# A change to a kernel

A Trainium2 kernel in Tile. Each change is traced through the code before it is run; then its result is given, and at the end why.

## The inputs

From the reference program:

~~~python
kernel_name = 'mk_xattn_seq_d4_seqx_r4_88f8f2'
~~~

The reference program's inputs, by name, type and shape:

~~~text
x: float32 [32, 128, 1024]
ctx_4096: float32 [32, 128, 1024]
mask_Bx1x4096_ff1: float32 [32, 1, 1024]
L0_xattn_W_in: float32 [384, 128]
L0_xattn_b_in: float32 [384]
L0_xattn_W_out: float32 [128, 128]
L0_xattn_b_out: float32 [128]
L1_xattn_Wq: float32 [1024, 1024]
L1_xattn_Aq: float32 [1024, 16]
L1_xattn_Bq: float32 [16, 1024]
L1_xattn_Wk: float32 [1024, 256]
L1_xattn_Ak: float32 [1024, 16]
L1_xattn_Bk: float32 [16, 256]
L1_xattn_Wv: float32 [1024, 256]
L1_xattn_Av: float32 [1024, 16]
L1_xattn_Bv: float32 [16, 256]
L1_xattn_Wo: float32 [1024, 1024]
L1_xattn_Ao: float32 [1024, 16]
L1_xattn_Bo: float32 [16, 1024]
L2_xattn_W_in: float32 [384, 128]
L2_xattn_b_in: float32 [384]
L2_xattn_W_out: float32 [128, 128]
L2_xattn_b_out: float32 [128]
L3_xattn_W1: float32 [6, 6]
L3_xattn_g1: float32 [6]
L3_xattn_b1: float32 [6]
L3_xattn_W2: float32 [3, 6]
L3_xattn_g2: float32 [3]
L3_xattn_b2: float32 [3]
L3_xattn_W3: float32 [1, 3]
L3_xattn_g3: float32 [1]
L3_xattn_b3: float32 [1]
~~~

## The kernel

This version passes the check below.

~~~python
import math
from contextlib import ExitStack
import concourse.bass as bass
import concourse.tile as tile
from concourse import mybir
from concourse.masks import make_identity
from concourse._compat import with_exitstack
F32 = mybir.dt.float32
U32 = mybir.dt.uint32
BF16 = mybir.dt.bfloat16
F16 = mybir.dt.float16
AF = mybir.ActivationFunctionType
ALU = mybir.AluOpType
AX = mybir.AxisListType
PSUM = bass.MemoryType.PSUM
DRAM = bass.MemoryType.DRAM
P = 128
B, C, T = 32, 128, 1024
NT = T // P
NH0, CH = 8, 64
DH0 = C // NH0
NCH = T // CH
NEG = -1000000000.0
EPS = 1e-05
NH1, NKV, HD = 32, 8, 32
KV = NKV * HD
R = 16
LORA = 2.0
KN = 30
KR = 32
TINY = 1e-20
LOWEST = -3.4028234663852886e38
CT = 2 * NT
NCK = B * NT // CT
CW = CT * KN
HALF_PI = math.pi / 2.0
def bcast(ap, axis, n):
    v = ap.unsqueeze(axis)
    shape = list(v.shape)
    shape[axis] = n
    return v.to_broadcast(shape)
@with_exitstack
def stacked_xattn_kernel(ctx: ExitStack, tc: tile.TileContext, io: dict, out: bass.AP):
    nc = tc.nc
    V, S, PE = nc.vector, nc.scalar, nc.tensor
    const = ctx.enter_context(tc.tile_pool(name="const", bufs=1))
    dram1 = ctx.enter_context(tc.tile_pool(name="dram1", bufs=1, space=DRAM))
    ident = const.tile([P, P], F32, name="ident")
    make_identity(nc, ident)
    eps_t = const.tile([P, 1], F32, name="eps_t")
    V.memset(eps_t, EPS)
    def small(name, n):
        t = const.tile([P, n], F32, name=name)
        nc.sync.dma_start(t, io[name].partition_broadcast(P))
        return t
    W1, g1, b1 = small("W1", 36), small("g1", 6), small("b1", 6)
    W2, g2, b2 = small("W2", 18), small("g2", 3), small("b2", 3)
    W3, g3, b3 = small("W3", 3), small("g3", 1), small("b3", 1)
    u1 = const.tile([P, 6, 3], F32, name="u1")
    ub = const.tile([P, 6], F32, name="ub")
    W1v = W1.rearrange("p (j i) -> p j i", i=6)
    V.tensor_reduce(ub, W1v[:, :, 3:6], AX.X, ALU.add)
    V.tensor_scalar(ub, ub, 1.0 / 3.0, None, ALU.mult)
    V.tensor_tensor(u1, W1v[:, :, 0:3], W1v[:, :, 3:6], ALU.add)
    V.tensor_tensor(u1, u1, bcast(ub, 2, 3), ALU.subtract)
    st1 = const.tile([P, 6, NCK, 6], F32, name="st1")
    NG = P // 4
    hl_d = dram1.tile([P, B, 2, NT * NG], BF16, name="hl_d")
    hi_d = dram1.tile([B * NT, KR, P], BF16, name="hi_d")
    co_d = dram1.tile([P, NCK, CW * 3], F32, name="co_d")
    att_d = dram1.tile([P, B * NT * KR], F32, name="att_d")
    x3_d = dram1.tile([P, B * NT * C], F32, name="x3_d")
    NKB, SW = T // P, 256
    w1_d = {n: dram1.tile([T // SW, P, NKB * SW], F32, name=f"w1_{n}") for n in "qo"}
    sa = ExitStack()
    l3 = sa.enter_context(tc.tile_pool(name="l3", bufs=1))
    kw = sa.enter_context(tc.tile_pool(name="kw", bufs=2))
    kq = sa.enter_context(tc.tile_pool(name="kq", bufs=1))
    w1p = sa.enter_context(tc.tile_pool(name="w1p", bufs=1))
    wts = sa.enter_context(tc.tile_pool(name="wts", bufs=1))
    wst = sa.enter_context(tc.tile_pool(name="wst", bufs=3))
    ins = sa.enter_context(tc.tile_pool(name="ins", bufs=1))
    act = sa.enter_context(tc.tile_pool(name="act", bufs=4))
    wk = sa.enter_context(tc.tile_pool(name="wk", bufs=1))
    tn = sa.enter_context(tc.tile_pool(name="tn", bufs=2))
    pd_ps = sa.enter_context(tc.tile_pool(name="pd_ps", bufs=2, space=PSUM))
    g_ps = sa.enter_context(tc.tile_pool(name="g_ps", bufs=1, space=PSUM))
    mm_ps = sa.enter_context(tc.tile_pool(name="mm_ps", bufs=2, space=PSUM))
    sc_ps = sa.enter_context(tc.tile_pool(name="sc_ps", bufs=2, space=PSUM))
    tr_ps = sa.enter_context(tc.tile_pool(name="tr_ps", bufs=1, space=PSUM))
    neg_one = l3.tile([P, 1], F32, name="neg_one")
    V.memset(neg_one, -1.0)
    ident16 = l3.tile([P, P], BF16, name="ident16")
    V.tensor_copy(ident16, ident)
    ones16 = l3.tile([P, P], BF16, name="ones16")
    V.memset(ones16, 1.0)
    xes = [l3.tile([P, NT, P], BF16, name=f"xe{i}") for i in range(2)]
    for xe in xes:
        V.memset(xe, 0.0)
    of_tile = l3.tile([3 * NT, NT], BF16, name="of_tile")
    with nc.allow_low_precision("0 and 1"):
        V.tensor_reduce(
            of_tile, ident[0 : 3 * NT, 0 : 3 * NT].rearrange("p (t i) -> p t i", i=3), AX.X, ALU.add
        )
    quad = l3.tile([P, 1], F32, name="quad")
    for q in range(4):
        V.memset(quad[32 * q : 32 * q + 32, :], 8.0 * q)
    cent = l3.tile([P, B * NT, 3], F32, name="cent")
    nc.sync.dma_start(cent, io["pts"].rearrange("(t p) i -> p t i", p=P))
    ctab = l3.tile([P, B, 3, 3, NT], BF16, name="ctab")
    rest = act.tile([P, B, 3, NT], F32, name="rest", tag="a4")
    V.tensor_copy(rest, cent.rearrange("p (b l) i -> p b i l", l=NT))
    for i in range(3):
        V.tensor_copy(ctab[:, :, :, i, :], rest)
        if i < 2:
            V.tensor_tensor(rest, rest, ctab[:, :, :, i, :], ALU.subtract)
    iota_p = l3.tile([P, 1], F32, name="iota_p")
    nc.gpsimd.iota(iota_p, pattern=[[0, 1]], base=0, channel_multiplier=1, allow_small_or_imprecise_dtypes=True)
    iota_l = l3.tile([P, NT, KN], BF16, name="iota_l")
    nc.gpsimd.iota(
        iota_l, pattern=[[1, NT], [0, KN]], base=0, channel_multiplier=0, allow_small_or_imprecise_dtypes=True
    )
    def work(tag):
        return w1p.tile([P, CW], F32, name=tag, tag=tag)
    def norms(b):
        p = ins.tile([P, T], F32, name="cx", bufs=2)
        nc.sync.dma_start(p, io["ctx"][b])
        sq = kq.tile([P, T], F32, name="sq")
        S.activation(sq, p, AF.Square)
        xx_ps = g_ps.tile([P, NT], F32, name="xx_ps", tag="g")
        for t in range(NT):
            PE.matmul(xx_ps[:, t : t + 1], sq[:, t * P : t * P + P], neg_one, start=True, stop=True)
        nxx = kw.tile([P, NT], F32, name="nxx")
        S.copy(nxx, xx_ps)
        rx = kq.tile([P, NT], F32, name="rx")
        S.activation(rx, xx_ps, AF.Copy, scale=0.5)
        xp = kq.tile([P, NT, 3], BF16, name="xp")
        for i in range(3):
            nc.gpsimd.tensor_copy(xp[:, :, i], rx)
            if i < 2:
                nc.gpsimd.tensor_tensor(rx, rx, xp[:, :, i], ALU.subtract)
        xt_ps = g_ps.tile([3 * NT, P], BF16, name="xt_ps", tag="g")
        PE.transpose(xt_ps, xp.rearrange("p t i -> p (t i)"), ident16)
        xr = kq.tile([3 * NT, P], BF16, name="xr")
        S.copy(xr, xt_ps)
        xe = xes[b % 2]
        nc.gpsimd.tensor_tensor(xe[0 : 3 * NT], bcast(xr, 1, NT), bcast(of_tile, 2, P), ALU.mult)
        return p, nxx, xe
    def topk(b, p, nxx, xe):
        idx = kw.tile([P, NT, KR], U32, name="idx")
        for t in range(NT):
            v = kw.tile([P, T], F32, name="v")
            for h in range(2):
                s = slice(512 * h, 512 * h + 512)
                pd = pd_ps.tile([P, 512], F32, name="pd")
                PE.matmul(pd, p[:, t * P : t * P + P], p[:, s], start=True, stop=False)
                PE.matmul(
                    pd, ones16, xe[:, 4 * h : 4 * h + 4, :].rearrange("p t n -> p (t n)"), start=False, stop=True
                )
                S.activation(v[:, s], pd, AF.Identity, bias=nxx[:, t : t + 1], scale=2.0)
            top = kw.tile([P, 8], F32, name="top")
            for r in range(KR // 8):
                ix = idx[:, t, 8 * r : 8 * r + 8]
                V.max(top, v)
                V.max_index(ix, top, v)
                if r < KR // 8 - 1:
                    V.match_replace(v, top, v, LOWEST)
            if t < NT - 1:
                yield
        n = slice(b * NT, (b + 1) * NT)
        ixt = kq.tile([P, NT, NG], U32, name="ixt")
        V.transpose(ixt.rearrange("p t g -> p (t g)"), idx.rearrange("p t k -> p (t k)"))
        u = kq.tile([P, NT, NG], U32, name="u")
        V.tensor_scalar(u, ixt, P - 1, None, ALU.bitwise_and)
        hl = kw.tile([P, 2, NT, NG], BF16, name="hl")
        V.tensor_copy(hl[:, 0], u)
        for q in range(4):
            h = slice(q * NG, q * NG + NG)
            nc.sync.dma_start(hi_d[n, :, h].rearrange("t k g -> k t g"), hl[h, 0])
        V.tensor_scalar(u, ixt, 7, None, ALU.logical_shift_right)
        V.tensor_scalar(hl[:, 1], u, quad, None, ALU.add)
        nc.sync.dma_start(hl_d[:, b], hl.rearrange("p e t g -> p e (t g)"))
        V.tensor_scalar(idx, idx, 7, None, ALU.logical_shift_right)
        lof = kw.tile([P, NT, KR], BF16, name="lof")
        V.tensor_copy(lof, idx)
        lofs[b] = lof
        yield
    lofs, cos = {}, {}
    def gather(b):
        H = KN // 2
        if b % 2 == 0:
            cos[b // 2] = kw.tile([P, CW, 3], F32, name="co")
        co = cos[b // 2]
        lof = lofs.pop(b)
        for t in range(NT):
            el = kw.tile([P, NT, KN], BF16, name="el")
            V.tensor_tensor(el, iota_l, bcast(lof[:, t, 0:KN], 1, NT), ALU.is_equal)
            for h in range(2):
                ks = slice(h * H, (h + 1) * H)
                oh = kw.tile([P, H, P], BF16, name="oh")
                nc.sync.dma_start(
                    oh.rearrange("p k n -> p (k n)"),
                    hi_d[b * NT + t, ks, :].rearrange("k n -> (k n)").partition_broadcast(P),
                )
                V.tensor_scalar(oh, oh, iota_p, None, ALU.is_equal)
                sel = kw.tile([P, H, 9, NT], F32, name="sel")
                for k0 in range(0, H, 5):
                    gps = g_ps.tile([P, 5, 9 * NT], F32, name="gps", tag="g")
                    for k in range(5):
                        PE.matmul(
                            gps[:, k, :],
                            oh[:, k0 + k, :],
                            ctab[:, b].rearrange("p i e l -> p (i e l)"),
                            start=True,
                            stop=True,
                        )
                    S.copy(sel[:, k0 : k0 + 5].rearrange("p k i l -> p k (i l)"), gps)
                a = sel.rearrange("p k (i e) l -> p (k i) e l", e=3)
                a0 = a[:, :, 0, :]
                G = nc.gpsimd
                G.tensor_tensor(a0, a0, a[:, :, 1, :], ALU.add)
                G.tensor_tensor(a0, a0, a[:, :, 2, :], ALU.add)
                a3 = a0.rearrange("p (k i) l -> p k i l", i=3)
                G.tensor_tensor(a3, a3, bcast(el[:, :, ks].rearrange("p l k -> p k l"), 2, 3), ALU.mult)
                G.tensor_tensor(a0[:, :, 0:4], a0[:, :, 0:4], a0[:, :, 4:8], ALU.add)
                G.tensor_tensor(a0[:, :, 0:2], a0[:, :, 0:2], a0[:, :, 2:4], ALU.add)
                c0 = ((b % 2) * NT + t) * KN + h * H
                G.tensor_tensor(
                    co[:, c0 : c0 + H, :].rearrange("p k i -> p (k i)"), a0[:, :, 0], a0[:, :, 1], ALU.add
                )
            yield
    def atan2(dst, y, x, signed_x):
        ay, q, t = work("ay"), work("q"), work("t")
        S.activation(ay, y, AF.Abs)
        if signed_x:
            ax = work("ax")
            S.activation(ax, x, AF.Abs)
        else:
            ax = x
        V.tensor_tensor(q, ax, ay, ALU.max)
        V.reciprocal(q, q)
        V.tensor_tensor(t, ax, ay, ALU.min)
        V.tensor_tensor(q, q, t, ALU.mult)
        S.activation(q, q, AF.Arctan)
        V.tensor_tensor(t, ay, ax, ALU.is_gt)
        V.tensor_scalar(t, t, -2.0, None, ALU.mult)
        V.scalar_tensor_tensor(q, t, 1.0, q, ALU.add, ALU.mult)
        V.scalar_tensor_tensor(q, t, -HALF_PI / 2.0, q, ALU.mult, ALU.add)
        if signed_x:
            V.tensor_scalar(t, x, 0.0, -2.0, ALU.is_lt, ALU.mult)
            V.scalar_tensor_tensor(q, t, 1.0, q, ALU.add, ALU.mult)
            V.scalar_tensor_tensor(q, t, -HALF_PI, q, ALU.mult, ALU.add)
        V.tensor_scalar(t, y, 0.0, -2.0, ALU.is_lt, ALU.mult)
        V.scalar_tensor_tensor(dst, t, 1.0, q, ALU.add, ALU.mult)
    def sph(c):
        cc = cos.pop(c)
        rel = []
        for i in range(3):
            d = work(f"r{i}")
            nc.gpsimd.tensor_tensor(
                d.rearrange("p (t k) -> p t k", k=KN),
                cc[:, :, i].rearrange("p (t k) -> p t k", k=KN),
                bcast(cent[:, c * CT : c * CT + CT, i], 2, KN),
                ALU.subtract,
            )
            rel.append(d)
        xr, yr, zr = rel
        s2, r2, w = work("s2"), work("rr"), work("w")
        S.activation(s2, xr, AF.Square)
        S.activation(w, yr, AF.Square)
        V.tensor_tensor(s2, s2, w, ALU.add)
        S.activation(w, zr, AF.Square)
        V.tensor_tensor(r2, s2, w, ALU.add)
        sxy = work("sxy")
        V.tensor_scalar(sxy, s2, TINY, None, ALU.max)
        S.activation(sxy, sxy, AF.Sqrt)
        V.tensor_scalar(w, r2, TINY, None, ALU.max)
        S.activation(cc[:, :, 0], w, AF.Sqrt)
        for y, x, q2 in ((zr, sxy, r2), (yr, xr, s2)):
            V.scalar_tensor_tensor(y, q2, TINY, y, ALU.is_ge, ALU.mult)
            V.scalar_tensor_tensor(x, q2, TINY, x, ALU.is_ge, ALU.mult)
            V.scalar_tensor_tensor(x, q2, TINY, x, ALU.is_lt, ALU.add)
        atan2(cc[:, :, 1], zr, sxy, False)
        atan2(cc[:, :, 2], yr, xr, True)
        for i in range(3):
            V.bn_stats(st1[:, i, c, :], cc[:, :, i])
            h = work(f"r{i}")
            nc.gpsimd.tensor_tensor(h, cc[:, :, (i + 1) % 3], cc[:, :, (i + 2) % 3], ALU.add)
            V.bn_stats(st1[:, 3 + i, c, :], h)
        nc.sync.dma_start(co_d[:, c], cc.rearrange("p n i -> p (n i)"))
    m_half = wts.tile([P, 1], F32, name="m_half")
    V.memset(m_half, -0.5)
    pm = wts.tile([P, 2], F32, name="pm")
    V.tensor_reduce(pm, ident.rearrange("p (g h d) -> p h g d", h=2, d=DH0), AX.XY, ALU.add)
    half = wts.tile([P, P], BF16, name="half")
    V.memset(half, 0.0)
    mkey = wts.tile([P, NCH // 2, CH], BF16, name="mkey")
    V.memset(mkey, 0.0)
    parts, left = [], NEG * math.sqrt(DH0)
    for i in range(3):
        m, e = math.frexp(left)
        parts.append(math.ldexp(float(int(m * 256)), e - 8))
        left -= parts[i]
    assert left == 0.0
    for d in range(2):
        hb = act.tile([P, 3, P], BF16, name=f"hb{d}", tag="a4")
        V.memset(hb, 0.0)
        for i in range(3):
            V.memset(hb[:, i, d * CH : d * CH + CH], parts[i])
            nc.sync.dma_start(half[3 * d + i : 3 * d + i + 1, :], hb[0:1, i, :])
    lw = {}
    for L in (0, 2):
        wi = wts.tile([P, 3 * C], F32, name=f"wi{L}")
        nc.sync.dma_start(wi, io[f"WiT{L}"])
        wo = wts.tile([P, C], F32, name=f"wo{L}")
        nc.sync.dma_start(wo, io[f"WoT{L}"])
        bi = wts.tile([P, 3], F32, name=f"bi{L}")
        nc.sync.dma_start(bi, io[f"bi{L}"])
        bk = wts.tile([P, 2], F32, name=f"bk{L}")
        V.tensor_scalar(bk, pm, bi[:, 1:2], None, ALU.mult)
        bo = wts.tile([P, 1], F32, name=f"bo{L}")
        nc.sync.dma_start(bo, io[f"bo{L}"])
        lw[L] = (wi, wo, bi, bk, bo)
    wkk = wts.tile([P, NKB, KV], F32, name="wkk")
    wv = wts.tile([P, NKB, KV], F32, name="wv")
    for nm, n in (("q", T), ("k", KV), ("v", KV), ("o", T)):
        at = act.tile([R, T], F32, name=f"at_{nm}", tag="a4")
        nc.sync.dma_start(at, io[f"A{nm}T"])
        bt = act.tile([R, n], F32, name=f"bt_{nm}", tag="a4")
        nc.sync.dma_start(bt, io[f"B{nm}"])
        for j in range(n // SW):
            c0 = j * SW
            w = {"k": wkk, "v": wv}.get(nm)
            if w is None:
                w = wst.tile([P, NKB, SW], F32, name="w1")
            nc.sync.dma_start(w, io[f"W{nm}"].rearrange("(k p) n -> p k n", p=P)[:, :, c0 : c0 + SW])
            for kb in range(NKB):
                ps = mm_ps.tile([P, SW], F32, name="lora_ps", tag="mm")
                PE.matmul(ps, at[:, kb * P : kb * P + P], bt[:, c0 : c0 + SW], start=True, stop=True)
                V.scalar_tensor_tensor(w[:, kb, :], ps, LORA, w[:, kb, :], ALU.mult, ALU.add)
            if nm in "qo":
                nc.sync.dma_start(w1_d[nm][j], w.rearrange("p k n -> p (k n)"))
    def w1_slice(nm, j):
        w = wst.tile([P, NKB, SW], F32, name="w1")
        nc.sync.dma_start(w.rearrange("p k n -> p (k n)"), w1_d[nm][j])
        return w
    vb = wts.tile([P, NCH, NH0 // 2, 2 * DH0 + 2], F32, name="vb")
    V.memset(vb, 0.0)
    for h in range(2):
        V.memset(vb[h * CH : h * CH + CH, :, :, 2 * DH0 + h : 2 * DH0 + h + 1], 1.0)
    vt = wts.tile([P, NKV, HD + 1], F32, name="vt")
    V.memset(vt, 1.0)
    def transposed(s4):
        ps = tr_ps.tile([P, 4, P], F32, name="tr", tag="tr")
        for j in range(4):
            PE.transpose(ps[:, j, :], s4[:, j * P : j * P + P], ident)
        return ps
    def weights_of(sps, nh, scale):
        n = sps.shape[2]
        mx = tn.tile([P, nh], F32, name="mx", tag=f"mx{nh}")
        V.tensor_reduce(mx, sps, AX.X, ALU.max)
        s = wk.tile([P, nh, n], F32, name="s", tag="s", bufs=2)
        V.tensor_tensor(s, sps, bcast(mx, 2, n), ALU.subtract)
        S.activation(s, s, AF.Exp, scale=scale)
        pt = wk.tile([P, 4, P], F32, name="pt", tag="pt", bufs=2)
        S.copy(pt, transposed(s.rearrange("p h k -> p (h k)")))
        return pt
    def chunk_attention(L, cx, mrow, mkey, xin):
        wi, wo, bi, bk, bo = lw[L]
        q = act.tile([P, T], F32, name="q", tag="a4")
        k = wk.tile([P, 2, T], F32, name="k")
        for h in range(2):
            s = slice(512 * h, 512 * h + 512)
            ps = mm_ps.tile([P, 512], F32, name="q_ps", tag="mm")
            PE.matmul(ps, wi[:, 0:C], cx[:, s], start=True, stop=True)
            S.activation(q[:, s], ps, AF.Identity, bias=bi[:, 0:1])
            ps = mm_ps.tile([P, 512], F32, name="k_ps", tag="mm")
            PE.matmul(ps, wi[:, C : 2 * C], cx[:, s], start=True, stop=True)
            for e in range(2):
                S.activation(k[:, e, s], ps, AF.Identity, bias=bk[:, e : e + 1], scale=pm[:, e : e + 1])
        yield
        wvh = wi[:, 2 * C : 3 * C].rearrange("p (g h d) -> p h g d", h=2, d=DH0)
        for g in range(2):
            ps = mm_ps.tile([P, NCH // 2, NH0 // 2, DH0], F32, name="v_ps", tag="mm")
            for j in range(NCH // 2):
                c0 = (g * (NCH // 2) + j) * CH
                for e in range(2):
                    PE.matmul(
                        ps[e * CH : e * CH + CH, j, :, :], cx[:, c0 : c0 + CH], wvh[:, e], start=True, stop=True
                    )
            for e in range(2):
                h = slice(e * CH, e * CH + CH)
                S.copy(vb[h, g * (NCH // 2) : (g + 1) * (NCH // 2), :, e * DH0 : (e + 1) * DH0], ps[h])
            yield
        ot = act.tile([P, T], F32, name="ot", tag="a4")
        for h in range(2):
            on = wk.tile([P, 4, C], F32, name="on")
            for g in range(4):
                if g % 2 == 0:
                    sps = [sc_ps.tile([P, 4, 2, CH], F32, name="s0_ps", tag="sc") for _ in range(2)]
                    for pr in range(4):
                        for d in range(2):
                            t0 = (8 * h + 2 * pr + d) * CH
                            for j in range(2):
                                r = slice(32 * (g + j), 32 * (g + j) + 32)
                                PE.matmul(
                                    sps[j][d * CH : d * CH + CH, pr, :, :],
                                    q[r, t0 : t0 + CH],
                                    k[r, :, t0 : t0 + CH],
                                    start=(pr == 0),
                                    stop=False,
                                )
                    for j in range(2):
                        PE.matmul(
                            sps[j], half, bcast(mkey[:, 4 * h : 4 * h + 4, :], 2, 2), start=False, stop=True
                        )
                    yield
                pt = weights_of(sps[g % 2].rearrange("p a e n -> p (a e) n"), NH0, 1.0 / math.sqrt(DH0))
                if g % 2 == 0:
                    ops = mm_ps.tile([P, 2, 4, 2 * DH0 + 2], F32, name="o0_ps", tag="mm")
                for pr in range(4):
                    for d in range(2):
                        PE.matmul(
                            ops[d * CH : d * CH + CH, g % 2, pr, :],
                            pt[:, pr, d * CH : d * CH + CH],
                            vb[:, 8 * h + 2 * pr + d, g, :],
                            start=True,
                            stop=True,
                        )
                if g % 2 == 1:
                    rc = tn.tile([P, 2, 4, 2], F32, name="rc0")
                    V.reciprocal(rc, ops[:, :, :, 2 * DH0 :])
                    for j in range(2):
                        c0 = (g - 1 + j) * 2 * DH0
                        V.tensor_tensor(
                            on[:, :, c0 : c0 + 2 * DH0].rearrange("p a (e d) -> p a e d", d=DH0),
                            ops[:, j, :, 0 : 2 * DH0].rearrange("p a (e d) -> p a e d", d=DH0),
                            bcast(rc[:, j], 3, DH0),
                            ALU.mult,
                        )
                yield
            S.activation(
                ot[:, 512 * h : 512 * h + 512],
                transposed(on.rearrange("p a c -> p (a c)")),
                AF.Identity,
                bias=bi[:, 2:3],
            )
        y = act.tile([P, T], F32, name="y", tag="a4")
        stt = tn.tile([P, 2, 6], F32, name="ln_st")
        for h in range(2):
            s = slice(512 * h, 512 * h + 512)
            ps = mm_ps.tile([P, 512], F32, name="out_ps", tag="mm")
            PE.matmul(ps, wo, ot[:, s], start=True, stop=True)
            V.scalar_tensor_tensor(y[:, s], ps, bo, mrow[:, s], ALU.add, ALU.mult)
            nc.gpsimd.tensor_tensor(y[:, s], y[:, s], xin[:, s], ALU.add)
            V.bn_stats(stt[:, h, :], y[:, s])
        mv = tn.tile([P, 2], F32, name="ln_mv")
        V.bn_aggr(mv, stt.rearrange("p h s -> p (h s)"))
        rs = tn.tile([P, 1], F32, name="ln_rs")
        nc.gpsimd.tensor_scalar(rs, mv[:, 1:2], EPS, None, ALU.add)
        nc.gpsimd.tensor_tensor(rs, rs, m_half, ALU.pow)
        V.tensor_scalar(y, y, mv[:, 0:1], rs, ALU.subtract, ALU.mult)
        yield y
    def grouped_attention(x1, cxt):
        xt = act.tile([P, NKB, P], F32, name="xt", tag="a4")
        for h in range(2):
            S.copy(xt[:, 4 * h : 4 * h + 4, :], transposed(x1[:, 512 * h : 512 * h + 512]))
        qt = act.tile([P, 8, P], F32, name="qt", tag="a4")
        yield
        for G in range(2):
            ps = mm_ps.tile([P, 4, P], F32, name="q1_ps", tag="mm")
            for i in range(4):
                if i % 2 == 0:
                    w = w1_slice("q", 2 * G + i // 2)
                for kb in range(NKB):
                    PE.matmul(
                        ps[:, i, :],
                        w[:, kb, i % 2 * P : i % 2 * P + P],
                        xt[:, kb, :],
                        start=(kb == 0),
                        stop=(kb == NKB - 1),
                    )
                if i % 2 == 1:
                    yield
            S.copy(qt[:, 4 * G : 4 * G + 4, :], ps)
        kt = wk.tile([P, 2, P], F32, name="kt")
        ps = mm_ps.tile([P, 2, P], F32, name="k1_ps", tag="mm")
        for G in range(2):
            for kb in range(NKB):
                PE.matmul(
                    ps[:, G, :], wkk[:, kb, G * P : G * P + P], cxt[:, kb, :], start=(kb == 0), stop=(kb == NKB - 1)
                )
        S.copy(kt, ps)
        yield
        ps = mm_ps.tile([P, NKV, HD], F32, name="v1_ps", tag="mm")
        for kb in range(NKB):
            PE.matmul(ps, cxt[:, kb, :], wv[:, kb, :], start=(kb == 0), stop=(kb == NKB - 1))
        S.copy(vt[:, :, 0:HD], ps)
        on = act.tile([P, 2, 4, 4, HD], F32, name="on1", tag="a4")
        ct = act.tile([P, 8, P], F32, name="ct", tag="a4")
        for G in range(2):
            for m in range(4):
                if m % 2 == 0:
                    sps = [sc_ps.tile([P, 4, P], F32, name="s1_ps", tag="sc") for _ in range(2)]
                    for i in range(4):
                        for j in range(2):
                            r = slice((m + j) * HD, (m + j) * HD + HD)
                            PE.matmul(sps[j][:, i, :], qt[r, 4 * G + i, :], kt[r, G, :], start=True, stop=True)
                    yield
                pt = weights_of(sps[m % 2], 4, 1.0 / math.sqrt(HD))
                if m % 2 == 0:
                    ops = mm_ps.tile([P, 2, 4, HD + 1], F32, name="o1_ps", tag="mm")
                for i in range(4):
                    PE.matmul(ops[:, m % 2, i, :], pt[:, i, :], vt[:, 4 * G + m, :], start=True, stop=True)
                if m % 2 == 1:
                    rc = tn.tile([P, 2, 4], F32, name="rc1")
                    V.reciprocal(rc, ops[:, :, :, HD])
                    V.tensor_tensor(
                        on[:, G, :, m - 1 : m + 1, :].rearrange("p i m d -> p m i d"),
                        ops[:, :, :, 0:HD],
                        bcast(rc, 3, HD),
                        ALU.mult,
                    )
                yield
            S.copy(ct[:, 4 * G : 4 * G + 4, :], transposed(on[:, G].rearrange("p i m d -> p (i m d)")))
        x2 = act.tile([P, T], F32, name="x2", tag="a4")
        for h in range(2):
            ps = mm_ps.tile([P, 2, SW], F32, name="o2_ps", tag="mm")
            for j in range(2):
                w = w1_slice("o", 2 * h + j)
                for kb in range(8):
                    PE.matmul(ps[:, j, :], ct[:, kb, :], w[:, kb, :], start=(kb == 0), stop=(kb == 7))
                yield
            s = slice(512 * h, 512 * h + 512)
            V.tensor_tensor(x2[:, s], ps.rearrange("p j n -> p (j n)"), x1[:, s], ALU.add)
        yield x2
    def layers(b, cx):
        xin = ins.tile([P, T], F32, name="xin")
        nc.sync.dma_start(xin, io["x"][b])
        cxt = ins.tile([P, NKB, P], F32, name="cxt")
        nc.sync.dma_start(cxt, io["ctxT"][b].rearrange("(k p) s -> p k s", p=P))
        mrow = ins.tile([P, T], F32, name="mrow")
        nc.sync.dma_start(mrow, io["mask"][b].partition_broadcast(P))
        mk = ins.tile([6, NCH // 2, CH], F32, name="mk")
        for d in range(2):
            nc.sync.dma_start(
                mk[3 * d : 3 * d + 3],
                io["mask"][b].rearrange("(a d n) -> d a n", d=2, n=CH)[d].partition_broadcast(3),
            )
        nc.gpsimd.tensor_scalar(mkey[0:6], mk, 0.0, None, ALU.is_le)
        for x1 in chunk_attention(0, cx, mrow, mkey, xin):
            yield
        for x2 in grouped_attention(x1, cxt):
            yield
        for x3 in chunk_attention(2, cx, mrow, mkey, x2):
            yield
        x3t = act.tile([P, NT, C], F32, name="x3t", tag="a4")
        for h in range(2):
            S.copy(x3t[:, 4 * h : 4 * h + 4, :], transposed(x3[:, 512 * h : 512 * h + 512]))
        nc.sync.dma_start(x3_d[:, b * NT * C : (b + 1) * NT * C], x3t.rearrange("p t c -> p (t c)"))
        yield
    ready = {0: norms(0)}
    def neighbours(b):
        first = topk(b, *ready[b]) if b < B else iter(())
        second = gather(b - 1) if b > 0 else iter(())
        for t in range(NT):
            next(first, None)
            next(second, None)
            if t == NT // 2 and b + 1 < B:
                ready[b + 1] = norms(b + 1)
            yield
        if b > 0 and b % 2 == 0:
            sph(b // 2 - 1)
            yield
    LS = 58
    for b in range(B + 1):
        near = neighbours(b)
        next(near, None)
        done = 1
        for n, _ in enumerate(layers(b, ready[b][0]) if b < B else ()):
            while done * LS < (n + 1) * (NT + 1):
                next(near, None)
                done += 1
        for _ in near:
            pass
    sa.close()
    with ExitStack() as st:
        l3 = st.enter_context(tc.tile_pool(name="bn", bufs=1))
        kw = st.enter_context(tc.tile_pool(name="bw", bufs=2))
        w1p = st.enter_context(tc.tile_pool(name="bx", bufs=2))
        sm_ps = st.enter_context(tc.tile_pool(name="sm_ps", bufs=1, space=PSUM))
        mean_ones = l3.tile([P, P], F32, name="mean_ones")
        V.memset(mean_ones, 1.0 / P)
        st2 = l3.tile([P, 3, NCK, 6], F32, name="st2")
        st3 = l3.tile([P, 1, NCK, 6], F32, name="st3")
        co = l3.tile([P, B * NT * KN, 3], F32, name="co")
        for c in range(NCK):
            nc.sync.dma_start(co[:, c * CW : c * CW + CW, :].rearrange("p n i -> p (n i)"), co_d[:, c])
        def work(tag):
            return w1p.tile([P, CW], F32, name=tag, tag=tag)
        def moments(name, stats, n):
            mv = l3.tile([P, n, 2], F32, name=f"mv_{name}")
            for j in range(n):
                V.bn_aggr(mv[:, j, :], stats[:, j, :, :].rearrange("p c s -> p (c s)"))
            mps = sm_ps.tile([P, 2 * n], F32, name=f"mps_{name}", tag="mps")
            mu = l3.tile([P, n], F32, name=f"mu_{name}")
            d = l3.tile([P, n], F32, name=f"d_{name}")
            V.tensor_copy(d, mv[:, :, 0])
            PE.matmul(mps[:, 0:n], mean_ones, d, start=True, stop=True)
            V.tensor_copy(mu, mps[:, 0:n])
            V.tensor_tensor(d, d, mu, ALU.subtract)
            V.tensor_tensor(d, d, d, ALU.mult)
            V.tensor_tensor(d, d, mv[:, :, 1], ALU.add)
            PE.matmul(mps[:, n : 2 * n], mean_ones, d, start=True, stop=True)
            V.tensor_copy(d, mps[:, n : 2 * n])
            return mu, d
        def bn_coefs(name, mu, var, n, g, bb):
            a = l3.tile([P, n], F32, name=f"a_{name}")
            cst = l3.tile([P, n], F32, name=f"c_{name}")
            S.activation(a, var, AF.Sqrt, bias=eps_t)
            V.reciprocal(a, a)
            V.tensor_tensor(a, a, g, ALU.mult)
            V.tensor_tensor(cst, mu, a, ALU.mult)
            V.tensor_tensor(cst, bb, cst, ALU.subtract)
            return a, cst
        def layer1_moments():
            m6, v6 = moments("1", st1, 6)
            mu = l3.tile([P, 6], F32, name="mu_u")
            var = l3.tile([P, 6, 2], F32, name="var_u")
            w = l3.tile([P, 6, 3], F32, name="w_u")
            V.tensor_tensor(w, u1, bcast(m6[:, 0:3], 1, 6), ALU.mult)
            V.tensor_reduce(mu, w, AX.X, ALU.add)
            V.tensor_tensor(w, u1, u1, ALU.mult)
            V.tensor_tensor(w, w, bcast(v6[:, 0:3], 1, 6), ALU.mult)
            V.tensor_reduce(var[:, :, 0], w, AX.X, ALU.add)
            for i in range(3):
                j, k = (i + 1) % 3, (i + 2) % 3
                V.tensor_tensor(w[:, :, i], u1[:, :, j], u1[:, :, k], ALU.mult)
                for n in (j, k):
                    V.tensor_tensor(v6[:, 3 + i : 4 + i], v6[:, 3 + i : 4 + i], v6[:, n : n + 1], ALU.subtract)
            V.tensor_tensor(w, w, bcast(v6[:, 3:6], 1, 6), ALU.mult)
            V.tensor_reduce(var[:, :, 1], w, AX.X, ALU.add)
            V.tensor_tensor(var[:, :, 0], var[:, :, 0], var[:, :, 1], ALU.add)
            V.tensor_scalar(var[:, :, 0], var[:, :, 0], 0.0, None, ALU.max)
            return mu, var[:, :, 0]
        def lrelu(dst, z):
            V.scalar_tensor_tensor(dst, z, 0.2, z, ALU.mult, ALU.max)
        a1, c1 = bn_coefs("1", *layer1_moments(), 6, g1, b1)
        ua = l3.tile([P, 6, 3], F32, name="ua")
        V.tensor_tensor(ua, u1, bcast(a1, 2, 3), ALU.mult)
        for c in range(NCK):
            cc = co[:, c * CW : c * CW + CW, :]
            acc = [work(f"r{i}") for i in range(3)]
            for j in range(6):
                z = work("h")
                S.activation(z, cc[:, :, 0], AF.Identity, scale=ua[:, j, 0:1], bias=c1[:, j : j + 1])
                for i in (1, 2):
                    V.scalar_tensor_tensor(z, cc[:, :, i], ua[:, j, i : i + 1], z, ALU.mult, ALU.add)
                y = work("q")
                lrelu(y, z)
                for i in range(3):
                    wij = W2[:, 6 * i + j : 6 * i + j + 1]
                    if j == 0:
                        S.activation(acc[i], y, AF.Copy, scale=wij)
                    else:
                        dst = cc[:, :, i] if j == 5 else acc[i]
                        V.scalar_tensor_tensor(dst, y, wij, acc[i], ALU.mult, ALU.add)
            for i in range(3):
                V.bn_stats(st2[:, i, c, :], cc[:, :, i])
        a2, c2 = bn_coefs("2", *moments("2", st2, 3), 3, g2, b2)
        for c in range(NCK):
            cc = co[:, c * CW : c * CW + CW, :]
            acc = work("r0")
            for i in range(3):
                z = work("h")
                S.activation(z, cc[:, :, i], AF.Identity, scale=a2[:, i : i + 1], bias=c2[:, i : i + 1])
                y = work("q")
                lrelu(y, z)
                if i == 0:
                    S.activation(acc, y, AF.Copy, scale=W3[:, 0:1])
                else:
                    dst = cc[:, :, 0] if i == 2 else acc
                    V.scalar_tensor_tensor(dst, y, W3[:, i : i + 1], acc, ALU.mult, ALU.add)
            V.bn_stats(st3[:, 0, c, :], cc[:, :, 0])
        a3, c3 = bn_coefs("3", *moments("3", st3, 1), 1, g3, b3)
        for c in range(NCK):
            cc = co[:, c * CW : c * CW + CW, :]
            z, y = work("h"), work("q")
            S.activation(z, cc[:, :, 0], AF.Identity, scale=a3, bias=c3)
            lrelu(y, z)
            yv = y.rearrange("p (t k) -> p t k", k=KN)
            mx = kw.tile([P, CT], F32, name="mx3")
            V.tensor_reduce(mx, yv, AX.X, ALU.max)
            V.tensor_tensor(yv, yv, bcast(mx, 2, KN), ALU.subtract)
            S.activation(y, y, AF.Exp)
            sm = kw.tile([P, CT], F32, name="sm3")
            V.tensor_reduce(sm, yv, AX.X, ALU.add)
            V.reciprocal(sm, sm)
            yp = kw.tile([P, CT, KR], F32, name="yp")
            V.memset(yp[:, :, KN:KR], 0.0)
            V.tensor_tensor(yp[:, :, 0:KN], yv, bcast(sm, 2, KN), ALU.mult)
            nc.sync.dma_start(att_d[:, c * CT * KR : (c + 1) * CT * KR], yp.rearrange("p t k -> p (t k)"))
    ag = ctx.enter_context(tc.tile_pool(name="ag", bufs=1))
    ab = ctx.enter_context(tc.tile_pool(name="ab", bufs=2))
    at_ps = ctx.enter_context(tc.tile_pool(name="at_ps", bufs=2, space=PSUM))
    po_ps = ctx.enter_context(tc.tile_pool(name="po_ps", bufs=2, space=PSUM))
    AS = 32768.0
    iot_hi = ag.tile([P, P, NG], BF16, name="iot_hi")
    nc.gpsimd.iota(iot_hi, pattern=[[1, P], [0, NG]], base=0, channel_multiplier=0,
                   allow_small_or_imprecise_dtypes=True)
    iot_lo = ag.tile([P, 32, NG], BF16, name="iot_lo")
    nc.gpsimd.iota(iot_lo, pattern=[[1, 32], [0, NG]], base=0, channel_multiplier=0,
                   allow_small_or_imprecise_dtypes=True)
    def rows_of(b, T4, x3t, wt):
        po = po_ps.tile([P, 4 * P], F32, name="po")
        for l in range(NT):
            PE.matmul(
                po,
                x3t[:, l, :],
                wt[:, l, :, :].rearrange("p t n -> p (t n)"),
                start=(l == 0),
                stop=(l == NT - 1),
            )
            if l % 2 == 1 and l < NT - 1:
                yield
        oc = ab.tile([P, 4, P], F32, name="oc")
        S.copy(oc, po.rearrange("p (t n) -> p t n", n=P))
        tr = po_ps.tile([P, 4, C], F32, name="tro")
        for t4 in range(4):
            PE.transpose(tr[:, t4, :], oc[:, t4, :], ident)
        y = ab.tile([P, 4, C], F32, name="yo")
        V.tensor_tensor(y, tr, x3t[:, 4 * T4 : 4 * T4 + 4, :], ALU.add)
        nc.sync.dma_start(out[b].rearrange("(t p) c -> p t c", p=P)[:, 4 * T4 : 4 * T4 + 4, :], y)
        yield
    before = iter(())
    def sums(b, before):
        x3t = ab.tile([P, NT, C], F32, name="x3t", bufs=3)
        nc.sync.dma_start(x3t, x3_d[:, b * NT * C : (b + 1) * NT * C])
        at = ab.tile([P, NT * KR], F32, name="att")
        nc.sync.dma_start(at, att_d[:, b * NT * KR : (b + 1) * NT * KR])
        hl = ab.tile([P, 2, NT, NG], BF16, name="hl")
        nc.sync.dma_start(hl.rearrange("p e t g -> p e (t g)"), hl_d[:, b])
        att = ab.tile([P, NT * KR], F32, name="attt")
        V.transpose(att, at)
        ap = ab.tile([P, 2, NT * KR], F16, name="ap")
        V.tensor_scalar(att, att, AS, None, ALU.mult)
        V.tensor_copy(ap[:, 0, :], att)
        V.tensor_tensor(att, att, ap[:, 0, :], ALU.subtract)
        V.tensor_copy(ap[:, 1, :], att)
        for T4 in range(NT // 4):
            wt = ab.tile([P, NT, 4, P], F32, name="wt")
            for t4 in range(4):
                t = 4 * T4 + t4
                oh = ab.tile([P, P, NG], F16, name="oh")
                V.tensor_tensor(oh, iot_hi, bcast(hl[:, 0, t, :], 1, P), ALU.is_equal)
                wm = ab.tile([P, 32, NG], F16, name="wm")
                V.tensor_tensor(wm, iot_lo, bcast(hl[:, 1, t, :], 1, 32), ALU.is_equal)
                wp = ab.tile([P, 2, 32, NG], F16, name="wp")
                for i in range(2):
                    V.tensor_tensor(
                        wp[:, i, :, :], wm, bcast(ap[:, i, t * NG : (t + 1) * NG], 1, 32), ALU.mult
                    )
                ps = at_ps.tile([P, NG, 32], F32, name="at_ps")
                for g in range(NG):
                    for i in range(2):
                        PE.matmul(ps[:, g, :], oh[:, :, g], wp[:, i, :, g], start=(i == 0), stop=(i == 1))
                next(before, None)
                S.activation(
                    wt[:, :, t4, :].rearrange("p l (q g) -> p l q g", g=NG),
                    ps.rearrange("p g (q l) -> p l q g", l=NT),
                    AF.Copy,
                    scale=1.0 / AS,
                )
            before = rows_of(b, T4, x3t, wt)
        return before
    for b in range(B):
        before = sums(b, before)
    for _ in before:
        pass
def kernel(**inputs):
    import numpy as np
    import concourse.bacc as bacc
    from concourse.bass_utils import run_bass_kernel_spmd
    a = {k: np.asarray(v) for k, v in inputs.items()}
    c = a["ctx_4096"]
    arrays = {
        "x": a["x"],
        "ctx": c,
        "ctxT": c.transpose(0, 2, 1),
        "pts": c[:, :3, :].transpose(0, 2, 1).reshape(B * T, 3),
        "mask": a["mask_Bx1x4096_ff1"].reshape(B, T),
    }
    for L in (0, 2):
        arrays[f"WiT{L}"] = a[f"L{L}_xattn_W_in"].T
        arrays[f"WoT{L}"] = a[f"L{L}_xattn_W_out"].T
        arrays[f"bi{L}"] = a[f"L{L}_xattn_b_in"].reshape(3, C).T
        arrays[f"bo{L}"] = a[f"L{L}_xattn_b_out"].reshape(C, 1)
    def by_blocks(w):
        return w.reshape(2, 4, 4, HD, -1).transpose(0, 2, 1, 3, 4).reshape(w.shape)
    for n in "qkvo":
        W, A, Bm = (a[f"L1_xattn_{m}{n}"] for m in "WAB")
        if n == "q":
            W, Bm = by_blocks(W.T).T, by_blocks(Bm.T).T
        if n == "o":
            W, A = by_blocks(W), by_blocks(A)
        arrays[f"W{n}"], arrays[f"A{n}T"], arrays[f"B{n}"] = W, A.T, Bm
    for n in ("W1", "g1", "b1", "W2", "g2", "b2", "W3", "g3", "b3"):
        arrays[n] = a[f"L3_xattn_{n}"].reshape(-1)
    nc = bacc.Bacc("TRN2", target_bir_lowering=False, num_devices=1)
    feed, io = {}, {}
    for name, v in arrays.items():
        v = np.ascontiguousarray(v)
        feed[f"in_{name}"] = v
        io[name] = nc.dram_tensor(f"in_{name}", v.shape, mybir.dt.from_np(v.dtype), kind="ExternalInput").ap()
    out = nc.dram_tensor("out", (B, T, C), F32, kind="ExternalOutput").ap()
    with tile.TileContext(nc) as tc:
        stacked_xattn_kernel(tc, io, out)
    r = run_bass_kernel_spmd(nc, [feed], core_ids=[0])
    return np.ascontiguousarray(np.asarray(r.results[0]["out"]).transpose(0, 2, 1))
~~~

## The check

Each version is built for the chip and then run in the instruction-level simulator with its race detector on. The run must end, and the outputs must be finite and agree with the reference within bounds. A version can fail by a data race, a semaphore race, a deadlock, NaN or inf, wrong values, a read of memory that it has not written, or a refusal by the build. The simulator fills memory that was never written with NaN and refuses most reads of bytes that still belong to an earlier tile. Tile gives a tile its slot at its first write; tiles of one tag take their slots in the order in which the code first writes them, while other ready work may be reordered; a deadlock over slots is found when the kernel is built. The race detector takes semaphore waits and drains, with what follows from them, as order. Queue order serves between TensorE's matmuls and transposes, except in the row-tile case below; on another engine it does not order a compute instruction's write after an earlier compute instruction's read, whatever the distance. It also counts as data races, when nothing orders them, two engines on one PSUM bank and 32-partition quadrant, reads included; two matmuls from different row tiles of one tiling mode into one bank and quadrant; and two Pool instructions in which different Q7 cores both read or both write the same 16 partitions, the cores being counted from each operand's start partition. A wait on an engine's compute instruction covers its earlier compute instructions. Most reads of SBUF or PSUM bytes last written under another tensor's name are refused, padding included.

## Change 1, to the kernel above

~~~diff
--- before.py
+++ after.py
@@ -1,4 +1,5 @@
 import math
+from collections import deque
 from contextlib import ExitStack
 import concourse.bass as bass
 import concourse.tile as tile
@@ -704,51 +705,74 @@
     ab = ctx.enter_context(tc.tile_pool(name="ab", bufs=2))
     at_ps = ctx.enter_context(tc.tile_pool(name="at_ps", bufs=2, space=PSUM))
     po_ps = ctx.enter_context(tc.tile_pool(name="po_ps", bufs=2, space=PSUM))
-    AS = 32768.0
+    AS, XS = 32768.0, 1024.0
+    assert XS * math.sqrt(T) < 65504.0
     iot_hi = ag.tile([P, P, NG], BF16, name="iot_hi")
     nc.gpsimd.iota(iot_hi, pattern=[[1, P], [0, NG]], base=0, channel_multiplier=0,
                    allow_small_or_imprecise_dtypes=True)
     iot_lo = ag.tile([P, 32, NG], BF16, name="iot_lo")
     nc.gpsimd.iota(iot_lo, pattern=[[1, 32], [0, NG]], base=0, channel_multiplier=0,
                    allow_small_or_imprecise_dtypes=True)
-    def rows_of(b, T4, x3t, wt):
-        po = po_ps.tile([P, 4 * P], F32, name="po")
-        for l in range(NT):
-            PE.matmul(
-                po,
-                x3t[:, l, :],
-                wt[:, l, :, :].rearrange("p t n -> p (t n)"),
-                start=(l == 0),
-                stop=(l == NT - 1),
+    def ordered(ins):
+        tc.keep_in_program_order(ins)
+    steps = deque()
+    def dense(b, T4, x3t, xs, wt):
+        po = []
+        def product(n):
+            l, i, j = n // 4, n // 2 % 2, n % 2
+            if n == 0:
+                po.append(po_ps.tile([P, 4 * P], F32, name="po"))
+            ordered(
+                PE.matmul(
+                    po[0],
+                    xs[:, i, l, :],
+                    wt[:, j, l, :, :].rearrange("p t n -> p (t n)"),
+                    start=(n == 0),
+                    stop=(n == 4 * NT - 1),
+                )
             )
-            if l % 2 == 1 and l < NT - 1:
-                yield
-        oc = ab.tile([P, 4, P], F32, name="oc")
-        S.copy(oc, po.rearrange("p (t n) -> p t n", n=P))
-        tr = po_ps.tile([P, 4, C], F32, name="tro")
-        for t4 in range(4):
-            PE.transpose(tr[:, t4, :], oc[:, t4, :], ident)
-        y = ab.tile([P, 4, C], F32, name="yo")
-        V.tensor_tensor(y, tr, x3t[:, 4 * T4 : 4 * T4 + 4, :], ALU.add)
-        nc.sync.dma_start(out[b].rearrange("(t p) c -> p t c", p=P)[:, 4 * T4 : 4 * T4 + 4, :], y)
-        yield
-    before = iter(())
-    def sums(b, before):
+            if n == 4 * NT - 1:
+                oc = ab.tile([P, 4, P], F32, name="oc")
+                S.activation(oc, po[0].rearrange("p (t n) -> p t n", n=P), AF.Copy, scale=1.0 / (AS * XS))
+                steps.insert(min(4, len(steps)), lambda: rows(oc))
+        def rows(oc):
+            tr = po_ps.tile([P, 4, C], F32, name="tro", bufs=1)
+            for t4 in range(4):
+                ordered(PE.transpose(tr[:, t4, :], oc[:, t4, :], ident))
+            y = ab.tile([P, 4, C], F32, name="yo")
+            V.tensor_tensor(y, tr, x3t[:, 4 * T4 : 4 * T4 + 4, :], ALU.add)
+            nc.sync.dma_start(out[b].rearrange("(t p) c -> p t c", p=P)[:, 4 * T4 : 4 * T4 + 4, :], y)
+        for n in range(4 * NT):
+            steps.append(lambda n=n: product(n))
+    def load(b):
         x3t = ab.tile([P, NT, C], F32, name="x3t", bufs=3)
         nc.sync.dma_start(x3t, x3_d[:, b * NT * C : (b + 1) * NT * C])
         at = ab.tile([P, NT * KR], F32, name="att")
         nc.sync.dma_start(at, att_d[:, b * NT * KR : (b + 1) * NT * KR])
         hl = ab.tile([P, 2, NT, NG], BF16, name="hl")
         nc.sync.dma_start(hl.rearrange("p e t g -> p e (t g)"), hl_d[:, b])
+        G = nc.gpsimd
         att = ab.tile([P, NT * KR], F32, name="attt")
         V.transpose(att, at)
         ap = ab.tile([P, 2, NT * KR], F16, name="ap")
-        V.tensor_scalar(att, att, AS, None, ALU.mult)
-        V.tensor_copy(ap[:, 0, :], att)
-        V.tensor_tensor(att, att, ap[:, 0, :], ALU.subtract)
-        V.tensor_copy(ap[:, 1, :], att)
+        G.tensor_scalar(att, att, AS, None, ALU.mult)
+        G.tensor_copy(ap[:, 0, :], att)
+        G.tensor_tensor(att, att, ap[:, 0, :], ALU.subtract)
+        G.tensor_copy(ap[:, 1, :], att)
+        xs = ab.tile([P, 2, NT, C], F16, name="xs", bufs=3)
+        xr = ab.tile([P, NT, C], F32, name="xr")
+        G.tensor_scalar(xr, x3t, XS, None, ALU.mult)
+        S.copy(xs[:, 0], xr)
+        G.tensor_tensor(xr, xr, xs[:, 0], ALU.subtract)
+        S.copy(xs[:, 1], xr)
+        return x3t, xs, hl, ap
+    ready = load(0)
+    for b in range(B):
+        x3t, xs, hl, ap = ready
         for T4 in range(NT // 4):
-            wt = ab.tile([P, NT, 4, P], F32, name="wt")
+            if T4 == 1 and b + 1 < B:
+                ready = load(b + 1)
+            wt = ab.tile([P, 2, NT, 4, P], F16, name="wt", bufs=3)
             for t4 in range(4):
                 t = 4 * T4 + t4
                 oh = ab.tile([P, P, NG], F16, name="oh")
@@ -756,27 +780,29 @@
                 wm = ab.tile([P, 32, NG], F16, name="wm")
                 V.tensor_tensor(wm, iot_lo, bcast(hl[:, 1, t, :], 1, 32), ALU.is_equal)
                 wp = ab.tile([P, 2, 32, NG], F16, name="wp")
-                for i in range(2):
-                    V.tensor_tensor(
-                        wp[:, i, :, :], wm, bcast(ap[:, i, t * NG : (t + 1) * NG], 1, 32), ALU.mult
-                    )
-                ps = at_ps.tile([P, NG, 32], F32, name="at_ps")
-                for g in range(NG):
+                V.tensor_tensor(
+                    wp, bcast(wm, 1, 2), bcast(ap[:, :, t * NG : (t + 1) * NG], 2, 32), ALU.mult
+                )
+                for h in range(2):
+                    ps = at_ps.tile([P, NG // 2, 2, 32], F32, name="at_ps")
+                    for g in range(NG // 2):
+                        gg = h * (NG // 2) + g
+                        ordered(PE.matmul(ps[:, g], oh[:, :, gg], wp[:, :, :, gg], start=True, stop=True))
+                        if gg % 4 == 3 and steps:
+                            steps.popleft()()
                     for i in range(2):
-                        PE.matmul(ps[:, g, :], oh[:, :, g], wp[:, i, :, g], start=(i == 0), stop=(i == 1))
-                next(before, None)
-                S.activation(
-                    wt[:, :, t4, :].rearrange("p l (q g) -> p l q g", g=NG),
-                    ps.rearrange("p g (q l) -> p l q g", l=NT),
-                    AF.Copy,
-                    scale=1.0 / AS,
-                )
-            before = rows_of(b, T4, x3t, wt)
-        return before
-    for b in range(B):
-        before = sums(b, before)
-    for _ in before:
-        pass
+                        S.copy(
+                            wt[:, i, :, t4, :].rearrange("p l (q g) -> p l q g", g=NG)[
+                                :, :, :, h * (NG // 2) : (h + 1) * (NG // 2)
+                            ],
+                            ps[:, :, i, :].rearrange("p g (q l) -> p l q g", l=NT),
+                        )
+                if t4 == 0 and (b, T4) != (0, 0):
+                    dense(*last)
+            last = (b, T4, x3t, xs, wt)
+    dense(*last)
+    while steps:
+        steps.popleft()()
 def kernel(**inputs):
     import numpy as np
     import concourse.bacc as bacc
~~~

### Trace

1. Hunks in order.
   - Import of `deque`.
   - `XS = 1024.0` and its assert.
   - `rows_of` becomes `dense`: 32 fp16 `product` steps per group, accumulated in `po`. A `rows` step uses `tro` (now `bufs=1`). Both put their TensorE work through `ordered`, which calls `tc.keep_in_program_order`.
   - `load(b)`: the splitting of `att` moves to Pool, and a new split of `x3t` into `xs` runs on Pool and ScalarE. New tags are `xs` (3 slots) and `xr`.
   - Main loop: `load(b + 1)` is issued at `T4 == 1`. `wt` becomes fp16 `[P, 2, NT, 4, P]` with `bufs=3`.
   - `wp` is made by one broadcast multiply. `ps` becomes `[P, NG // 2, 2, 32]`, two per `t4`, evacuated by two `S.copy`.
   - Steps are popped when `gg % 4 == 3`. `dense(*last)` is queued after `t4 == 0`, and the queue is drained at the end.

2. PSUM space. NG = 128/4 = 32, so `ps` is 16·2·32·4 = 4096 bytes, two banks; two slots take four. `po` takes two banks and `tro` one, giving seven of eight. One matmul writes 64 fp32 (256 bytes) at a multiple of 256, so it never crosses a bank. Space holds.

3. SBUF space in `ab`: x3t 12 KiB, xs 12, xr 8, wt 16·3 = 48, oh 16, wm 4, wp 8, oc 4, yo 4, and att, hl, attt and ap 2 each. That is 124 KiB, plus 10 for the iotas and a few for `const`, well under about 208 KiB.

4. Do `start=True` matmuls for successive g spoil each other in one bank? The Trainium skill's PSUM page states that `first_mm` clears bits over the bank and leaves the data. Each `ps[:, g]` gets exactly one matmul, so nothing later needs its bits. In `po`, `start=(n == 0)` opens the only group in its own bank. Closed.

5. Values. Is fp16 `wt` lossless? For one (n, q, l) at most one neighbour of a query contributes, since the `KN` indices are distinct and the two padding weights are zero. So PSUM holds an fp16 value already, and `S.copy` to F16 is exact. Attention ≤ 1 times 32768 fits fp16. Layer-normalised x is at most about sqrt(1024) = 32, times 1024 = 32768, below 65504. The four products (i, j) give (xhi+xlo)(whi+wlo), and the scale is `1.0 / (AS * XS)`. Values hold.

6. Operand shapes and engines. `bcast(wm, 1, 2)` is [P, 2, 32, 32], and `bcast(ap[...], 2, 32)` is the same. `S.copy` has destination and source [P, 8, 4, 16]. In `load`, Pool touches only att, ap, x3t, xr and xs, all in SBUF. Each new tile is written before it is read: `xs[:, 0]` by `S.copy` before Pool subtracts it, and `xs[:, 1]` before any product. No fault here.

7. Does the queue keep pace? Call k = 2b + T4, from 0 to 63. Pops occur at gg = 3, 7, ..., 31: eight per `t4`, 32 per k. Work per group is 4·NT = 32 products plus one `rows`, which is 33. The queue therefore grows by about one per group.
   - k=1: nothing to pop at `t4 == 0`, 32 added, 24 popped, 8 left.
   - k=2: 8 popped; product 31 of group 0 inserts `rows`; 32 added; 24 popped; 9 left.
   - k=3: 10 left. In general 7 + k are left at the end of k, up to k=26, which ends with 33: four products of group 25, `rows`, then 28 products.

8. Continuation past k=26. k=27 pops the `rows` and 31 products of group 25. It leaves product 31 of group 25 and 32 of group 26. No `rows` is inserted in this trip, so 33 are left. k=28 pops product 31 of group 25, `rows`, and 30 products of group 26, leaving 2 + 32. k=29 leaves 3 + 32. At the start of k (k ≥ 28), the queue begins with k − 27 products of group k − 3.

9. Which slot do those products hold? They read `wt` of group k − 3. `wt` has `bufs=3`, so `wt(k)` needs the slot of `wt(k − 3)`. Its first write is the `S.copy` after h = 0 of t4 = 0. Can the outstanding products still run before it? TensorE may proceed through h = 0 and h = 1 using both `at_ps` slots, with 4 + 4 = 8 pops between. For k = 35 the residue is 8, the last of which is the pop at gg = 31 of t4 = 0; `wt(32)` is then released and the copies go on. The backlog survives up to there.

10. k = 36 (b = 18, T4 = 0): the residue is 9 products of group 33.
   - Eight pop during t4 = 0. Product 31 of group 33 remains, reading `wt(33)`.
   - Both `ps` tiles of t4 = 0 are full. Their `S.copy` write `wt(36)`, which waits for `wt(33)`'s slot; slots are held by 33, 34 and 35.
   - t4 = 1, h = 0 needs a third `ps`, whose slot is freed only by those copies.
   - Product 31 of group 33 is traced after gg = 3 of that `ps`, and both go through `ordered(...)`, so it may not pass those four matmuls.

   The cycle is: `ps` matmul → `S.copy` into `wt(36)` → release of `wt(33)` → product 31 → the same `ps` matmul.

11. Can reordering open the cycle? Without the order, product 31 would be ready and could be hoisted. The body of `keep_in_program_order` is not printed, but its name and its use on every TensorE instruction of this phase pin the order. The final `while steps` drain comes after all 64 groups, too late for k = 36.

12. Other slots. `x3t` and `xs` have three slots, and load(b+1) at k = 2b+1 needs group k − 4 finished. That lag is reached only much later. `po` has two slots, with one group open at a time and its `oc` read behind it. `tro` with one slot is read by `V.tensor_tensor`. None binds sooner.

13. Weighing. Space, values and operand rules hold. The queue takes 32 steps per group while 33 are produced, and 64 groups are enough to exceed what three `wt` slots and two `ps` slots absorb, at k = 36. With TensorE order pinned this holds on every schedule and should be found over slots when the kernel is built. The forecast is a deadlock.

Verdict before the run: it deadlocks (chance of passing: 6 in 100).

### Result

The version deadlocked.

~~~text
DeadlockException: Deadlock detected!
Tile x3t_69478 (needed by I-69479, InstDMACopy from kernel.py::749) is waiting for a slot of tag 'x3t' (without tag= or offset=, a tile's tag is its name) of pool 'ab' (bufs=3); all of that tag's slots are held by x3t_68107, x3t_68564, x3t_69021.
Tile hl_69939 (needed by I-69940, InstDMACopy from kernel.py::753) is waiting for a slot of tag 'hl' (without tag= or offset=, a tile's tag is its name) of pool 'ab' (bufs=2); all of that tag's slots are held by hl_69025, hl_69482.
Tile ap_69943 (needed by I-69945, InstTensorCopy from kernel.py::759) is waiting for a slot of tag 'ap' (without tag= or offset=, a tile's tag is its name) of pool 'ab' (bufs=2); all of that tag's slots are held by ap_69029, ap_69486.
Tile att_71765 (needed by I-71766, InstDMACopy from kernel.py::751) is waiting for a slot of tag 'att' (without tag= or offset=, a tile's tag is its name) of pool 'ab' (bufs=2); all of that tag's slots are held by att_70851, att_71308.
Tile wt_69259 (needed by I-69287, InstTensorCopy from kernel.py::794) is waiting for a slot of tag 'wt' (without tag= or offset=, a tile's tag is its name) of pool 'ab' (bufs=3); all of that tag's slots are held by wt_68583, wt_68802, wt_69040.
Tile at_ps_69318 (needed by I-69319, InstMatmult from kernel.py::790) is waiting for a slot of tag 'at_ps' (without tag= or offset=, a tile's tag is its name) of pool 'at_ps' (bufs=2); all of that tag's slots are held by at_ps_69266, at_ps_69289.
Tile oh_69426 (needed by I-69427, InstTensorTensor from kernel.py::779) is waiting for a slot of tag 'oh' (without tag= or offset=, a tile's tag is its name) of pool 'ab' (bufs=2); all of that tag's slots are held by oh_69312, oh_69374.
Tile wp_69430 (needed by I-69431, InstTensorTensor from kernel.py::783) is waiting for a slot of tag 'wp' (without tag= or offset=, a tile's tag is its name) of pool 'ab' (bufs=2); all of that tag's slots are held by wp_69316, wp_69378.
[cut]
~~~

## Trying a fix

Step 10 found it: `wt_69259` is group 36, its slots held by 33 to 35 (`wt_68583`, `wt_68802`, `wt_69040`); `at_ps_69318` is the third `ps`. The other printed waits follow; the rest is cut. A repair must supply a thirty-third pop per group.

~~~diff
--- before.py
+++ after.py
@@ -789,5 +789,5 @@
                         gg = h * (NG // 2) + g
                         ordered(PE.matmul(ps[:, g], oh[:, :, gg], wp[:, :, :, gg], start=True, stop=True))
-                        if gg % 4 == 3 and steps:
+                        if (gg % 4 == 3 or (t4, gg) == (3, 0)) and steps:
                             steps.popleft()()
                     for i in range(2):
~~~

Group 1 now pops 25 steps after its 32 are queued, leaving 7 products. Each later `t4 == 0` pops those 7 and `rows`, emptying the queue; the residue stays 7. Group k - 3 is thus finished before `wt(k)` needs its slot, and `x3t` and `xs` are released in time. No storage is added. `rows` directly follows product 31, which only makes its transposes wait for `oc`. Races or value faults hidden by the build failure remain the risk. Chance of passing: 88 in 100.

The patched version passed the check.

The pass confirms that the build no longer deadlocks and that the outputs agree with the reference within the bounds; it was a simulator run, not one on a chip. The patch cures the imbalance. It gives up the four-step gap before `rows`, except for group 62. "must supply a thirty-third pop per group" is too strong: queueing one step fewer would balance as well. "only makes its transposes wait for `oc`" is too narrow: under the pinned order the matmuls traced after those transposes wait for `oc` too. The number in "`wt_69259` is group 36" is the trace's; the message prints no group.

## Why change 1 failed

The deciding rule is that a slot is freed only when its readers have finished, so under a pinned TensorE order a deferred reader must be traced before any matmul that waits for that slot, directly or, as here, through the copies that free its own slot. It comes from the code and the message.

Before the change, `rows_of` yielded four times and `next(before, None)` resumed it four times per group. No backlog could build up, and no `ordered` call pinned TensorE.

On a chip. The build stops while the instructions are being ordered, so no program exists and nothing reaches a chip.

The trace in hindsight. The forecast was right, and by the real cause; steps 7 to 10 decided it. Step 11 read `keep_in_program_order` from its name, since its body is not printed, and the result supports that reading.

The failing build could not test steps 4 and 5, nor all of step 6. The patched version keeps those lines, and its pass supports the use of `start`, the values and the operand rules there for the inputs that were run.

To carry over. When a change spreads deferred work over a queue popped at fixed points in pinned TensorE order, count steps added against steps popped per round, including any step that a step inserts. Carry the surplus to the last round and compare it with the slots the deferred steps still hold.
